# A change to a kernel

A Trainium2 kernel in raw Bass. Each change is traced through the code before it is run; then its result is given, and at the end why.

## The inputs

From the reference program:

~~~python
kernel_name = 'mk_early_fusion_d1_tok_img1024_r4_a8685e'
~~~

The reference program's inputs, by name, type and shape:

~~~text
x: float32 [8, 256, 64, 2]
txt: float32 [8, 512, 256]
L0_tok_log_dt: float32 [256]
L0_tok_inv_A_real: float32 [256, 64]
L0_tok_A_imag: float32 [256, 64]
L0_tok_B_ri: float32 [256, 64, 2]
L0_attn_Wq: float32 [256, 1024]
L0_attn_Wk: float32 [256, 256]
L0_attn_Wv: float32 [256, 256]
L0_attn_Wo: float32 [1024, 256]
L0_ffn_Wr: float32 [256, 8]
L0_ffn_br: float32 [8]
L0_ffn_W1: float32 [8, 256, 512]
L0_ffn_b1: float32 [8, 512]
L0_ffn_W2: float32 [8, 512, 256]
L0_ffn_b2: float32 [8, 256]
~~~

## The kernel

This version passes the check below. Parts that the changes do not touch are left out, as marked.

~~~python
import math
from contextlib import ExitStack
import numpy as np
import concourse.bass as bass
from concourse import mybir
P = 128
NB, SEQ, D = 8, 768, 256
IMG, TXT = 256, 512
NS = 64
HEADS, KV, DH = 16, 4, 64
GH = HEADS // KV
TT = SEQ // P
IT = IMG // P
KC = D // P
TOK = NB * SEQ
# ... lines 16 to 21 stand in the diff
NT = TOK * TOPK // P + NE
F32 = mybir.dt.float32
F32R = mybir.dt.float32r
I32 = mybir.dt.int32
# ... lines 26 to 29 left out
def hold(eng, sem, value):
    eng.wait_ge(sem, value)
    eng.nop(nofuse=True)
class Tally:
    def __init__(self, eng, sem, base=0):
        self.eng, self.sem, self.base, self.n = eng, sem, base, 0
    def mark(self, ins):
        self.n += 1
        ins.then_inc(self.sem, 1)
# ... lines 39 to 45 stand in the diff
    SL = 16
    LOG2E, MAGIC = 1.4426950408889634, 12582912.0
    LN2HI, LN2LO = 0.693359375, -2.12194440e-4
    with ExitStack() as ctx:
        def sb(name, shape, dt=F32):
            return ctx.enter_context(nc.sbuf_tensor(name, shape, dt))
        logdt, dt = sb("logdt", [P, HH]), sb("dt", [P, HH])
        inva, aim = sb("inva", [P, HH, NS]), sb("aim", [P, HH, NS])
# ... lines 54 to 68 left out
        ps = ctx.enter_context(nc.psum_tensor("ps_v", [P, 8, 512], F32))
# ... lines 70 to 73 left out
        stored = sem("v_stored")
        id_ready = sem("v_id_ready")
        with nc.Block() as block:
            @block.sync
            def _(sp):
                sp.dma_start(logdt[:], io["log_dt"].rearrange("(a p) -> p a", p=P), allow_slow_non_contiguous=True).then_inc(loaded_a, 16)
                sp.dma_start(inva[:], io["inv_A_real"].rearrange("(a p) n -> p a n", p=P)).then_inc(loaded_a, 16)
                sp.dma_start(aim[:], io["A_imag"].rearrange("(a p) n -> p a n", p=P)).then_inc(loaded_a, 16)
# ... lines 82 to 87 stand in the diff
                    for j in range(4):
                        for c in range(NB):
# ... lines 90 to 95 stand in the diff
                pool.wait_ge(id_ready, 1)
                pool.affine_select(out=ident[:], in_=ident[:], compare_op=ALU.not_equal, fill=1.0, base=0,
                                   pattern=[[-1, P]], channel_multiplier=1).then_inc(id_ready, 1)
            @block.scalar
            def _(act):
                act.wait_ge(loaded_a, 64)
                act.activation(nat[0][:], inva[:].rearrange("p a n -> p (a n)"), ACT.Exp).then_inc(exp_done, 1)
                for q in range(4):
                    act.wait_ge(tr_c, q + 1)
                    act.activation(ct[:].rearrange("p c r h -> p (c r h)")[:, 512 * q:512 * q + 512], ps[:, 1 + q], ACT.Copy).then_inc(ct_ready, 1)
                for q in range(8):
                    act.wait_ge(bank_full, q + 1)
                    act.activation(kt[:, 8 * q:8 * q + 8, :], ps[:, q].rearrange("p (q b) -> p q b", b=BN), ACT.Copy).then_inc(bank_out, 1)
            @block.tensor
            def _(pe):
# ... lines 111 to 136 left out
            def _(v):
# ... lines 138 to 202 left out
                for c in range(NB):
                    cr, ci = over(ct[:, c, 0], AN), over(ct[:, c, 1], AN)
                    mark(v.tensor_tensor(t1, bare[:], cr, ALU.mult))
                    mark(v.tensor_tensor(t2, baim[:], ci, ALU.mult))
                    mark(v.tensor_tensor(t3, bare[:], ci, ALU.mult))
                    link(v.scalar_tensor_tensor(out=t4, in0=baim[:], scalar=-1.0, in1=cr, op0=ALU.mult, op1=ALU.mult))
# ... lines 209 to 308 stand in the diff
    CT = HALF // P
    GRP = 2 * CT
    NG = STEPS // GRP
    RING = 4
    HL = 2 * DH
    HH = DH // 2
# ... lines 315 to 323 stand in the diff
    ROTS = [PAIRS, PAIRS, PAIRS + [("k", 0), ("k", 1)], PAIRS]
# ... lines 325 to 337 stand in the diff
        qp, kp = sb("a_qp", [P, 2, 2, SEQ], F32R), sb("a_kp", [P, 2, 2, SEQ], F32R)
        qT = sb("a_qT", [P, 2, GH, SEQ], F32R)
        kT = sb("a_kT", [P, 2, 2, SEQ], F32R)
        vraw, val = sb("a_vraw", [P, TT, KV * DH]), sb("a_val", [P, 2, TT, DH])
        nmax, rsum, inv = sb("a_nmax", [P, RING]), sb("a_rsum", [P, RING]), sb("a_inv", [P, RING])
        prob = sb("a_prob", [P, RING, SEQ])
        probT = sb("a_probT", [P, 2, TT, 2, HALF])
        oT = sb("a_oT", [P, 2, HALF])
        S = ctx.enter_context(nc.psum_tensor("ps_s", [P, 2, 2, 512], F32))
# ... lines 347 to 353 stand in the diff
        t_done, probT_ready, pv_done, o_out = sem("a_t_done"), sem("a_probT_ready"), sem("a_pv_done"), sem("a_o_out")
        o_stored = [sem(f"a_o_stored{q}") for q in range(2)]
        def wait(eng, s, value):
            if not isinstance(value, int) or value > 0:
                eng.wait_ge(s, value)
        def loop(eng, iteration, drain):
            for g in range(KV):
                iteration(0, g)
            with eng.Fori(1, NB - 1) as b:
                for g in range(KV):
                    iteration(b, g)
            for g in range(KV):
                iteration(NB - 1, g)
# ... lines 367 to 373 stand in the diff
            if last_batch(b) and g == KV - 1:
                return []
            rows = USES[g][:len(Q_USES)] if last_batch(b) else USES[g]
            return [(use_no(b, g, n), s, job, c, h, rot_no(b, g, n // 2), n // 2 + sum(len(u) for u in ROTS[:g])) for n, (s, job, c, h) in enumerate(rows)]
        def rots(b, g):
            if last_batch(b) and g == KV - 1:
                return []
            rows = PAIRS if last_batch(b) else ROTS[g]
            return [(rot_no(b, g, n), n + sum(len(u) for u in ROTS[:g]), ROT_AT[job, c], job, c, use_no(b, g, 2 * n + 2)) for n, (job, c) in enumerate(rows)]
        def real(i, n):
            return n >= 0 or not (isinstance(i, int) and i == 0)
        last_batch = lambda b: isinstance(b, int) and b == NB - 1
        last_it = lambda i: isinstance(i, int) and i == NIT - 1
        def where(s):
            s %= STEPS
            return (s // GRP) % 2, (s % GRP) // 2, s % 2, s // GRP // 2
# ... lines 390 to 405 stand in the diff
                            for h in range(2):
                                at = DH * (x ^ w) + HH * h
                                sp.dma_start(kT[at:at + HH, par, w, :].bitcast(F32), kp[HH * g:HH * g + HH, x, h, :].bitcast(F32)).then_inc(k_in[par], 16)
                def move_q(par, rot):
                    sp.wait_ge(dve, rot * LINKS + LINKS)
                    for x in range(2):
                        for h in range(2):
                            at = DH * x + HH * h
                            for j in range(GH):
                                sp.dma_start(qT[at:at + HH, par, j, :].bitcast(F32), qp[HH * j:HH * j + HH, x, h, :].bitcast(F32)).then_inc(q_in[par], 16)
                def iteration(b, g):
                    i, par = b * KV + g, g % 2
# ... lines 418 to 432 stand in the diff
                move_q(0, len(FIRST_ROTS) - 1)
                loop(sp, iteration, None)
            @block.tensor
# ... lines 436 to 442 stand in the diff
                                last = pe.matmul(X[:, KV * DH * t:KV * DH * (t + 1)], xn[:, k, tok], wv[:, k, :], start=(k == 0), stop=(k == KC - 1))
                    else:
                        for k in range(KC):
                            w = wq[:, k, h, P * g:P * g + P] if job == "q" else wk[:, k, h, :]
                            last = pe.matmul(X[:, 0:HALF], w, xn[:, k, HALF * c:HALF * c + HALF], start=(k == 0), stop=(k == KC - 1))
                    last.then_inc(x_done, 1)
                def scores(b, g, s):
# ... lines 450 to 454 left out
                    wait(pe, exp_ready, i * STEPS + s - 1)
# ... lines 456 to 460 left out
                def turn_probs(i, s):
                    pe.wait_ge(norm_ready, i * STEPS + s + 1)
                    for half in range(2):
                        wait(pe, probT_ready, (i * STEPS + s) * 2 - 1 + half)
# ... lines 465 to 468 left out
                def values(i, par, g, kt):
                    if g == 0 and kt == 0:
                        pe.wait_ge(v_ready, i + 1)
                    if kt == 0:
                        pe.wait_ge(probT_ready, (i * NG + g) * 2 * GRP + 2 * GRP)
                        wait(pe, o_out, i * NG + g)
# ... lines 475 to 485 left out
                def iteration(b, g):
                    i, par = b * KV + g, g % 2
                    now = {s: rest for rest in uses(b, g) for s in (rest[1],)}
                    for s in range(STEPS):
                        scores(b, g, s)
                        if s in now:
# ... lines 492 to 506 stand in the diff
            @block.scalar
# ... lines 508 to 514 stand in the diff
                    else:
                        if h == 0 and not (isinstance(rot, int) and rot < 2):
                            act.wait_ge(dve, (rot - 2) * LINKS + 4)
                        out = act.activation(raw[:, at % 2, h, :], X[:, 0:HALF], ACT.Copy)
                    out.then_inc(x_out, 1)
                def exps(i, s):
                    act.wait_ge(max_ready, i * STEPS + s + 1)
                    wait(act, t_done, (i * STEPS + s - RING + 1) * 2)
# ... lines 523 to 525 left out
                def copy_probT(i, s):
                    hp, t, j, c = where(s)
                    g = s // GRP
                    if s % GRP == 0:
                        wait(act, pv_done, i * NG + g - 1)
                    for half in range(2):
                        act.wait_ge(t_done, (i * STEPS + s) * 2 + half + 1)
                        act.activation(probT[:, g % 2, CT * half:CT * half + CT, j, P * t:P * t + P],
                                       T[:, half, 0:HALF].rearrange("p (k q) -> p k q", k=CT), ACT.Copy).then_inc(probT_ready, 1)
                def copy_o(i, g):
                    act.wait_ge(pv_done, i * NG + g + 1)
                    wait(act, o_stored[g % 2], (i * (NG // 2) + g // 2) * 16)
                    act.activation(oT[:, g % 2, :], O[:, 0:HALF], ACT.Copy).then_inc(o_out, 1)
                def store_o(i, g):
                    act.wait_ge(o_out, i * NG + g + 1)
                    it, gg = (i, g) if g >= 0 else (i - 1, g + NG)
                    act.dma_start(oT_d[it][:, gg % 2, HALF * (gg // 2):HALF * (gg // 2) + HALF], oT[:, g % 2, :]).then_inc(o_stored[g % 2], 16)
# ... lines 543 to 551 left out
                def iteration(b, g):
                    i = b * KV + g
                    now = {s: rest for rest in uses(b, g) for s in (rest[1],)}
                    for s in range(STEPS):
                        if real(i, s - 1):
                            exps(i, s - 1)
                        if s in now:
                            n, _, job, c, h, rot, at = now[s]
                            evacuate(n, job, c, h, rot, at, b + 1)
                        back(i, s)
                def drain():
                    exps(NIT - 1, STEPS - 1)
                    for s in range(STEPS, STEPS + LAG + GRP + 2):
                        back(NIT - 1, s)
# ... lines 566 to 572 stand in the diff
            def _(pool):
                with pool.Fori(0, NIT * STEPS // RING) as k:
                    for s in range(RING):
                        hold(pool, inv_ready, k * RING + s + 1)
                        pool.tensor_scalar(prob[:, s, :], prob[:, s, :], inv[:, s:s + 1], 1.0, ALU.mult, ALU.mult).then_inc(norm_ready, 1)
            @block.vector
            def _(v):
                def rotate(rot, at, job, c, part, made, free):
# ... lines 581 to 587 left out
                    if part == 0:
                        wait(v, dve, k.base)
                        v.wait_ge(x_out, made)
# ... lines 591 to 597 left out
                    v.wait_ge(dve, k.base + k.n)
                    if part == 2:
                        k.mark(v.tensor_tensor(out[0], prod[:, 0, :], prod[:, 1, :], ALU.subtract))
                        k.mark(v.tensor_tensor(out[1], prod[:, 2, :], prod[:, 3, :], ALU.add))
                    if part == 3:
                        if free:
                            v.wait_ge(*free)
                        for h in range(2):
                            k.mark(v.tensor_copy(parts[:, 0, h, tok], out[h]))
# ... lines 607 to 612 stand in the diff
                def maxima(i, s):
                    v.wait_ge(scores_ready, i * STEPS + s + 1)
                    v.tensor_reduce(nmax[:, s % RING:s % RING + 1], S[:, s % 2, :, 0:HALF], AX.XY, ALU.max, negate=True).then_inc(max_ready, 1)
                def invert(i, s):
                    v.wait_ge(exp_ready, i * STEPS + s + 1)
                    v.reciprocal(inv[:, s % RING:s % RING + 1], rsum[:, s % RING:s % RING + 1]).then_inc(inv_ready, 1)
                def iteration(b, g):
                    i, par = b * KV + g, g % 2
                    moved = {"q": (q_in[par], (b * 2 + (g // 2 + 1)) * (Q_MOVES * 16)), "k": (k_in[1], (b * 2 + 2) * (K_MOVES * 16))}
                    for s in range(STEPS):
                        maxima(i, s)
                        if real(i, s - 1):
                            invert(i, s - 1)
# ... lines 626 to 639 stand in the diff
    w1, w2, b1, b2 = weights
    with ExitStack() as ctx:
        def sb(name, shape, dt=F32):
            return ctx.enter_context(nc.sbuf_tensor(name, shape, dt))
        wo = sb("r_wo", [P, KV * 2, D])
        wr, br = sb("r_wr", [P, KC, NE]), sb("r_br", [P, NE])
# ... lines 646 to 648 left out
        st, mv = sb("r_st", [P, TT, 6]), sb("r_mv", [P, TT, 2])
        ve, sd, y, y2, rstd = (sb(f"r_s{n}", [P, TT]) for n in range(5))
        xn = sb("r_xn", [P, 2, TT, D])
# ... lines 652 to 666 left out
        w_in, const = sem("r_w_in"), sem("r_const")
        h_in = [sem(f"r_h_in{q}") for q in range(2)]
        oT_in = [sem(f"r_oT_in{q}") for q in range(3)]
        oT_free, h1_ready, var_ready, sd_ready, xn_ready = (sem(f"r_{n}") for n in ("oT_free", "h1_ready", "var_ready", "sd_ready", "xn_ready"))
        rstd_ready, run_ready, xn_free = sem("r_rstd_ready"), sem("r_run_ready"), sem("r_xn_free")
        tr_done, xT_ready, lg_done = sem("r_tr_done"), sem("r_xT_ready"), sem("r_lg_done")
        mask_ready, count_done, gap_ready, ex_ready, idx_ready = (sem(f"r_{n}") for n in ("mask_ready", "count_done", "gap_ready", "ex_ready", "idx_ready"))
        table_dve, table_ready, zeroed = (sem(f"r_{n}") for n in ("table_dve", "table_ready", "zeroed"))
        norm_dve, pick_dve, place_dve = sem("r_norm_dve"), sem("r_pick_dve"), sem("r_place_dve")
# ... lines 676 to 686 left out
        with nc.Block() as block:
            @block.sync
            def _(sp):
                sp.dma_start(wo[:], io["Wo"].rearrange("(k p) n -> p k n", p=P)).then_inc(w_in, 16)
                sp.dma_start(wr[:], io["Wr"].rearrange("(k p) n -> p k n", p=P)).then_inc(w_in, 16)
                sp.dma_start(br[:], io["br"].unsqueeze(0).to_broadcast([P, NE])).then_inc(w_in, 16)
                oT_b = oT_d.rearrange("(b g) p h s -> b p g h s", g=KV)
                sp.nop().then_inc(oT_free, 3)
                def load(b):
                    for t in range(TT):
                        sp.wait_ge(oT_free, b * TT + t + 1)
                        for g in range(KV):
                            sp.dma_start(oT[:, t % 3, g], oT_b[b][:, g, :, P * t:P * t + P]).then_inc(oT_in[t % 3], 16)
                load(0)
                sp.dma_start(w1[:], io["W1"].rearrange("e (c p) f -> p e c f", p=P)).then_inc(weights_in, 16)
                load(1)
                sp.dma_start(b1[:], io["b1"].unsqueeze(0).to_broadcast([P, NE, FF])).then_inc(weights_in, 16)
                load(2)
                sp.dma_start(w2[:], io["W2"].rearrange("e (c p) f -> p e c f", p=P)).then_inc(weights_in, 16)
                load(3)
                sp.dma_start(b2[:], io["b2"].unsqueeze(0).to_broadcast([P, NE, D])).then_inc(weights_in, 16)
# ... lines 708 to 718 left out
            def _(pool):
                pool.memset(ones[:], 1.0).then_inc(const, 1)
                pool.wait_ge(const, 1)
                pool.affine_select(out=below[:], in_=ones[:], compare_op=ALU.is_gt, fill=0.0, base=0,
                                   pattern=[[1, P]], channel_multiplier=-1).then_inc(const, 1)
                pool.iota(eight[:], [[1, NE]], base=0, channel_multiplier=0, allow_small_or_imprecise_dtypes=True).then_inc(const, 1)
                pool.iota(base[:], [[STRIDE, NE]], base=0, channel_multiplier=0, allow_small_or_imprecise_dtypes=True).then_inc(const, 1)
                pool.iota(tile_no[:], [[1, NT]], base=0, channel_multiplier=0, allow_small_or_imprecise_dtypes=True).then_inc(const, 1)
                pool.memset(zeros[:], 0.0).then_inc(const, 1)
                pool.nop().then_inc(xn_free, 2)
                with pool.Fori(0, NB // 2) as k:
                    for q in range(2):
                        hold(pool, idx_ready, k * 2 + q + 2)
                        for t in range(TT):
                            for e in range(TOPK):
                                pool.indirect_dma_start(out=xs_d, out_offset=bass.IndirectOffsetOnAxis(ap=idx[:, q, e, t:t + 1], axis=0),
                                                        in_=xn[:, q, t, :], in_offset=None).then_inc(scattered[q], 16)
                        pool.wait_ge(scattered[q], k * (TT * TOPK * 16) + TT * TOPK * 16)
                        pool.nop().then_inc(xn_free, 1)
            @block.tensor
            def _(pe):
                def project(b, t):
                    pe.wait_ge(oT_in[t % 3], b * (TT // 3 * KV * 16) + (t // 3 + 1) * KV * 16)
# ... lines 742 to 745 left out
                def turn(b, q):
                    pe.wait_ge(xn_ready, b + 1)
                    for n in range(3):
# ... lines 749 to 751 left out
                        last.then_inc(tr_done, 1)
# ... lines 753 to 782 left out
            def _(act):
# ... lines 784 to 793 left out
                def load(b, q):
                    act.dma_start(h1[:, b, 0:IT, :], img_d[b].rearrange("(t p) d -> p t d", p=P)).then_inc(h_in[q], 16)
                    act.dma_start(h1[:, b, IT:TT, :], io["txt"][b].rearrange("(t p) d -> p t d", p=P)).then_inc(h_in[q], 16)
# ... lines 797 to 810 left out
            def _(v):
                def add(b, q, t):
# ... lines 813 to 820 left out
                def norm(b, q):
                    k = Tally(v, norm_dve, b * NORM)
                    k.n = TT
                    hold(v, norm_dve, k.base + k.n)
                    for t in range(TT):
                        k.mark(v.bn_aggr(mv[:, t, :], st[:, t, :]))
                    v.wait_ge(norm_dve, k.base + k.n)
                    v.tensor_scalar(ve[:], mv[:, :, 1], EPS, None, ALU.add).then_inc(var_ready, 1)
                    v.wait_ge(sd_ready, b + 1)
                    k.link(v.reciprocal(y[:], sd[:]))
                    k.link(v.tensor_tensor(y2[:], y[:], y[:], ALU.mult))
                    k.link(v.tensor_tensor(y2[:], y2[:], ve[:], ALU.mult))
                    k.link(v.tensor_scalar(y2[:], y2[:], -0.5, 1.5, ALU.mult, ALU.add))
                    assert k.n == NORM
                    v.tensor_tensor(rstd[:], y[:], y2[:], ALU.mult).then_inc(rstd_ready, 1)
                    v.wait_ge(rstd_ready, b + 1)
                    v.wait_ge(xn_free, b + 1)
                    for t in range(TT):
                        last = v.tensor_scalar(xn[:, q, t, :], h1[:, b, t, :], mv[:, t, 0:1], rstd[:, t:t + 1], ALU.subtract, ALU.mult)
                    last.then_inc(xn_ready, 1)
# ... lines 841 to 903 left out
    last = sb("t_last", [P, 1])
    jr, e, start, ind = (sb(f"t_{x}", [P, NT]) for x in ("jr", "e", "start", "ind"))
    k = Tally(v, dve)
    link, mark = k.link, k.mark
# ... lines 908 to 923 left out
        link(v.scalar_tensor_tensor(out=start[:], in0=ind[:], scalar=cnt[:, x:x + 1], in1=start[:], op0=ALU.mult, op1=ALU.add))
# ... lines 925 to 928 left out
def experts(nc, sem, ident, xs_d, ys_d, exp_i, src_i, pos, move, weights):
    RING = 4
    w1, w2, b1, b2 = weights
    with ExitStack() as ctx:
        def sb(name, shape, dt=F32):
            return ctx.enter_context(nc.sbuf_tensor(name, shape, dt))
        x, xT = sb("e_x", [P, RING, D]), sb("e_xT", [P, 2, D])
        h, hT, y = sb("e_h", [P, 2, FF]), sb("e_hT", [P, 2, FF]), sb("e_y", [P, RING, D])
        X = ctx.enter_context(nc.psum_tensor("ps_ex", [P, 2, 512], F32))
# ... lines 938 to 940 left out
        x_in = [sem(f"e_x_in{q}") for q in range(RING)]
        xt_done, xT_ready, h_done, h_ready, ht_done, hT_ready, y_done, y_ready = (
            sem(f"e_{n}") for n in ("xt_done", "xT_ready", "h_done", "h_ready", "ht_done", "hT_ready", "y_done", "y_ready"))
        stored = [sem(f"e_stored{q}") for q in range(RING)]
        def wait(eng, s, value):
            if not isinstance(value, int) or value > 0:
                eng.wait_ge(s, value)
# ... lines 948 to 963 left out
        with nc.Block() as block:
            @block.sync
            def _(sp):
                def load(j, n):
                    row = sp.value_load(at(src_i, j), min_val=0, max_val=SLOTS - P)
                    sp.dma_start(x[:, n, :], xs_d[bass.ds(row, P), :]).then_inc(x_in[n], 16)
                for n in range(RING):
                    load(n, n)
                def tile(j, n):
                    if more(j, RING):
                        sp.wait_ge(xt_done, j + 1)
                        load(j + RING, n)
                loop(sp, tile)
            @block.tensor
            def _(pe):
# ... lines 979 to 991 left out
                def turn_h(j, q):
                    pe.wait_ge(h_ready, j + 1)
                    wait(pe, hT_ready, j - 1)
# ... lines 995 to 997 left out
                def down(j, q, ex):
                    pe.wait_ge(hT_ready, j + 1)
                    wait(pe, y_ready, j - 1)
# ... lines 1001 to 1017 left out
            def _(act):
                def copy_x(j, q):
                    act.wait_ge(xt_done, j + 1)
                    wait(act, h_done, j - 1)
                    act.activation(xT[:, q, :], X[:, q, 0:D], ACT.Copy).then_inc(xT_ready, 1)
                def relu_h(j, q):
                    act.wait_ge(ht_done, j + 1)
                    wait(act, y_done, j - 1)
                    act.activation(hT[:, q, :], HT[:, q, :], ACT.Relu).then_inc(hT_ready, 1)
                def store(j, n):
                    act.wait_ge(y_ready, j + 1)
                    act.dma_start(ys_d[j], y[:, n, :]).then_inc(stored[n], 16)
                def tile(j, n):
                    q = n % 2
                    if more(j, 1):
                        copy_x(j + 1, 1 - q)
                    relu_h(j, q)
                    if not (isinstance(j, int) and j < 2):
                        store(j - 2, (n - 2) % RING)
                copy_x(0, 0)
                loop(act, tile)
                for n in (2, 3):
                    store(NT - RING + n, n)
                for n in range(RING):
                    act.wait_ge(stored[n], NT // RING * 16)
            @block.vector
            def _(v):
                def bias_h(j, q):
                    ex = v.value_load(at(exp_i, j), min_val=0, max_val=NE - 1)
                    v.wait_ge(h_done, j + 1)
                    wait(v, ht_done, j - 1)
                    v.tensor_tensor(h[:, q, :], H[:, q, :], b1[:, bass.ds(ex, 1), :].rearrange("p o f -> p (o f)"), ALU.add).then_inc(h_ready, 1)
                def bias_y(j, n):
# ... lines 1051 to 1053 left out
                    wait(v, stored[n], (j >> 2) * 16)
                    v.tensor_tensor(y[:, n, :], Y[:, q, 0:D], b2[:, bass.ds(ex, 1), :].rearrange("p o f -> p (o f)"), ALU.add).then_inc(y_ready, 1)
# ... lines 1056 to 1069 left out
def combine(nc, sem, ys_d, h1, pos, gate, out):
    with ExitStack() as ctx:
        def sb(name, shape, dt=F32):
            return ctx.enter_context(nc.sbuf_tensor(name, shape, dt))
# ... lines 1074 to 1076 left out
        part, res = sb("c_part", [P, TT, D]), sb("c_res", [P, 2, TT, D])
        idx_ready, gt_ready, part_ready, res_ready = (sem(f"c_{n}") for n in ("idx_ready", "gt_ready", "part_ready", "res_ready"))
        gathered = [sem(f"c_gathered{q}") for q in range(2)]
        stored = [sem(f"c_stored{q}") for q in range(2)]
        with nc.Block() as block:
            @block.vector
            def _(v):
# ... lines 1084 to 1086 left out
                def total(b, k, q):
# ... lines 1088 to 1094 left out
                    v.wait_ge(stored[q], k * 16 + 16)
# ... lines 1096 to 1109 left out
            def _(pool):
                with pool.Fori(0, NB // 2) as k:
                    for q in range(2):
                        hold(pool, idx_ready, k * 2 + q + 1)
                        for t in range(TT):
                            for e in range(TOPK):
                                pool.indirect_dma_start(out=yg[:, q, e, t, :], out_offset=None, in_=ys_d.rearrange("t p d -> (t p) d"),
                                                        in_offset=bass.IndirectOffsetOnAxis(ap=idx[:, q, e, t:t + 1], axis=0)).then_inc(gathered[q], 16)
            @block.sync
            def _(sp):
                for q in range(2):
                    sp.nop().then_inc(stored[q], 16)
                with sp.Fori(0, NB // 2) as k:
                    for q in range(2):
                        sp.wait_ge(res_ready, k * 2 + q + 1)
                        sp.dma_start(out[k * 2 + q].rearrange("(t p) d -> p t d", p=P), res[:, q]).then_inc(stored[q], 16)
                for q in range(2):
                    sp.wait_ge(stored[q], NB // 2 * 16 + 16)
def program(nc, x, txt, log_dt, inv_A_real, A_imag, B_ri, Wq, Wk, Wv, Wo, Wr, br, W1, b1, W2, b2, rotary, out):
# ... lines 1129 to 1135 stand in the diff
    with ExitStack() as ctx:
        def sb(name, shape, dt=F32):
            return ctx.enter_context(nc.sbuf_tensor(name, shape, dt))
# ... lines 1139 to 1147 stand in the diff
        run, base = sb("run", [P, NE]), sb("base", [P, NE])
        exp_i, src_i = sb("exp_i", [P, NT], I32), sb("src_i", [P, NT], I32)
        tail_i, move = sb("tail_i", [P, NE], I32), sb("move", [P, NE])
        with ExitStack() as held:
            def weight(name, shape):
                return held.enter_context(nc.sbuf_tensor(name, shape, F32))
            weights = (weight("ew1", [P, NE, KC, FF]), weight("ew2", [P, NE, FC, D]), weight("eb1", [P, NE, FF]), weight("eb2", [P, NE, D]))
            route(nc, sem, io, ident, img_d, oT_d, xs_d, h1, pos, gate, run, base, exp_i, src_i, tail_i, move, weights, sem("weights_in"))
            experts(nc, sem, ident, xs_d, ys_d, exp_i, src_i, pos, move, weights)
# ... lines 1157 to 1181 left out
~~~

## The check

Each version is built for the chip and then run in the instruction-level simulator with its race detector on. The run must end, and the outputs must be finite and agree with the reference within bounds. A version can fail by a data race, a semaphore race, a deadlock, NaN or inf, wrong values, a read of memory that it has not written, or a refusal by the build. The simulator fills memory that was never written with NaN and refuses most reads of bytes that still belong to an earlier tile.

## Change 1, to the kernel above

~~~diff
--- before.py
+++ after.py
@@ -16,6 +16,7 @@
 NE, FF, TOPK = 8, 512, 2
 FC = FF // P
 EPS = 1e-5
+LOADED = (5 * KC + 1) * 16
 NIT = NB * KV
 STRIDE = TOK + P
 SLOTS = NE * STRIDE
@@ -39,7 +40,7 @@
         return self.n
     def link(self, ins):
         self.eng.wait_ge(self.sem, self.base + self.mark(ins))
-def vandermonde(nc, sem, io, ident, img_d):
+def vandermonde(nc, sem, io, ident, img_d, table, wq, wk, wv, loaded):
     AN, BN = 4, 64
     GM = NB * AN
     HH = IMG // P
@@ -82,6 +83,15 @@
                 sp.dma_start(bri[:], io["B_ri"].rearrange("(a p) n r -> p a n r", p=P)).then_inc(loaded_a, 16)
                 for c in range(NB):
                     sp.dma_start(cnat[:, c], io["x"][c].rearrange("(a p) n r -> p a n r", p=P)).then_inc(loaded_c, 16)
+                for c in range(KC):
+                    rows = slice(P * c, P * c + P)
+                    sp.dma_start(wv[:, c], io["Wv"][rows]).then_inc(loaded, 16)
+                    for h in range(2):
+                        half = slice(DH // 2 * h, DH // 2 * (h + 1))
+                        for w, name in ((wk, "Wk"), (wq, "Wq")):
+                            sp.dma_start(w[:, c, h].rearrange("p (x d) -> p x d", d=DH // 2),
+                                         io[name][rows].rearrange("p (x d) -> p x d", d=DH)[:, :, half]).then_inc(loaded, 16)
+                sp.dma_start(table[:], io["rotary"]).then_inc(loaded, 16)
                 out = img_d.rearrange("c (q j) (a b) -> j c a q b", j=4, a=AN)
                 for hh in range(HH):
                     sp.wait_ge(bank_out, 4 * (hh + 1))
@@ -90,6 +100,7 @@
                             sp.dma_start(out[j, c][:, hh * 32:hh * 32 + 32, :],
                                          kt[32 * j + AN * c:32 * j + AN * (c + 1), hh * 32:hh * 32 + 32, :]).then_inc(stored, 16)
                 sp.wait_ge(stored, 16 * HH * 4 * NB)
+                sp.wait_ge(loaded, LOADED)
             @block.gpsimd
             def _(pool):
                 pool.memset(ident[:], 0.0).then_inc(id_ready, 1)
@@ -209,100 +220,7 @@
                     mark(v.tensor_tensor(gre[:, c], t1, t2, ALU.subtract))
                     v.tensor_tensor(gim[:, c], t4, t3, ALU.subtract).then_inc(g_ready, 1)
                     v.wait_ge(g_ready, c + 1)
-def norm_in(nc, sem, io, ident, img_d, xnT_d):
-    with ExitStack() as ctx:
-        def sb(name, shape, dt=F32):
-            return ctx.enter_context(nc.sbuf_tensor(name, shape, dt))
-        x = sb("n_x", [P, 2, TT, D])
-        st = sb("n_st", [P, TT, 6])
-        mv = sb("n_mv", [P, TT, 2])
-        ve, sd, y, y2 = (sb(f"n_s{n}", [P, TT]) for n in range(4))
-        rstd = sb("n_rstd", [P, TT])
-        xn = sb("n_xn", [P, 2, TT, D])
-        xt = sb("n_xt", [P, 2, KC, SEQ])
-        ps = ctx.enter_context(nc.psum_tensor("ps_n", [P, 2, 3, 512], F32))
-        x_in = [sem(f"n_x_in{q}") for q in range(2)]
-        xn_free, ps_free = sem("n_xn_free"), sem("n_ps_free")
-        dve, var_ready, sd_ready, xn_ready = sem("n_dve"), sem("n_var_ready"), sem("n_sd_ready"), sem("n_xn_ready")
-        tr_done, xt_ready = sem("n_tr_done"), sem("n_xt_ready")
-        stored = [sem(f"n_stored{q}") for q in range(2)]
-        LINKS = 2 * TT + 5
-        with nc.Block() as block:
-            @block.sync
-            def _(sp):
-                def load(b, q):
-                    sp.dma_start(x[:, q, 0:IT, :], img_d[b].rearrange("(t p) d -> p t d", p=P)).then_inc(x_in[q], 16)
-                    sp.dma_start(x[:, q, IT:TT, :], io["txt"][b].rearrange("(t p) d -> p t d", p=P)).then_inc(x_in[q], 16)
-                for q in range(2):
-                    sp.nop().then_inc(stored[q], 16)
-                    load(q, q)
-                with sp.Fori(1, NB // 2) as k:
-                    for q in range(2):
-                        sp.wait_ge(xn_ready, k * 2 + q - 1)
-                        load(k * 2 + q, q)
-            @block.vector
-            def _(v):
-                with v.Fori(0, NB // 2) as k:
-                    for q in range(2):
-                        b = k * 2 + q
-                        t = Tally(v, dve, b * LINKS)
-                        link, mark = t.link, t.mark
-                        hold(v, x_in[q], k * 32 + 32)
-                        for i in range(TT):
-                            mark(v.bn_stats(st[:, i, :], x[:, q, i, :]))
-                        hold(v, dve, t.base + t.n)
-                        for i in range(TT):
-                            mark(v.bn_aggr(mv[:, i, :], st[:, i, :]))
-                        v.wait_ge(dve, t.base + t.n)
-                        v.tensor_scalar(ve[:], mv[:, :, 1], EPS, None, ALU.add).then_inc(var_ready, 1)
-                        v.wait_ge(sd_ready, b + 1)
-                        link(v.reciprocal(y[:], sd[:]))
-                        link(v.tensor_tensor(y2[:], y[:], y[:], ALU.mult))
-                        link(v.tensor_tensor(y2[:], y2[:], ve[:], ALU.mult))
-                        link(v.tensor_scalar(y2[:], y2[:], -0.5, 1.5, ALU.mult, ALU.add))
-                        link(v.tensor_tensor(rstd[:], y[:], y2[:], ALU.mult))
-                        assert t.n == LINKS
-                        v.wait_ge(xn_free, b + 1)
-                        for i in range(TT):
-                            last = v.tensor_scalar(xn[:, q, i, :], x[:, q, i, :], mv[:, i, 0:1], rstd[:, i:i + 1], ALU.subtract, ALU.mult)
-                        last.then_inc(xn_ready, 1)
-            @block.tensor
-            def _(pe):
-                pe.nop().then_inc(xn_free, 2)
-                with pe.Fori(0, NB // 2) as k:
-                    for q in range(2):
-                        pe.wait_ge(xn_ready, k * 2 + q + 1)
-                        pe.wait_ge(ps_free, k * 2 + q + 1)
-                        for n in range(3):
-                            for m in range(4):
-                                c, i = (4 * n + m) // TT, (4 * n + m) % TT
-                                last = pe.transpose(ps[:, q, n, P * m:P * m + P], xn[:, q, i, P * c:P * c + P], ident[:])
-                            if n < 2:
-                                last.then_inc(tr_done, 1)
-                        last.then_inc(xn_free, 1)
-            @block.scalar
-            def _(act):
-                act.nop().then_inc(ps_free, 2)
-                with act.Fori(0, NB // 2) as k:
-                    for q in range(2):
-                        b = k * 2 + q
-                        act.wait_ge(var_ready, b + 1)
-                        act.activation(sd[:], ve[:], ACT.Sqrt).then_inc(sd_ready, 1)
-                        act.wait_ge(stored[q], k * 16 + 16)
-                        for n in range(3):
-                            if n < 2:
-                                act.wait_ge(tr_done, b * 2 + n + 1)
-                            else:
-                                act.wait_ge(xn_free, b + 3)
-                            out = act.activation(xt[:, q].rearrange("p c s -> p (c s)")[:, 512 * n:512 * n + 512], ps[:, q, n], ACT.Copy)
-                            if n < 2:
-                                out.then_inc(xt_ready, 1)
-                        out.then_inc(ps_free, 1)
-                        act.wait_ge(ps_free, b + 3)
-                        act.dma_start(xnT_d[b], xt[:, q]).then_inc(stored[q], 16)
-                for q in range(2):
-                    act.wait_ge(stored[q], 16 * (NB // 2) + 16)
-def attention(nc, sem, io, ident, xnT_d, oT_d):
+def attention(nc, sem, io, ident, img_d, oT_d, table, wq, wk, wv, loaded):
     LAG = 3
     STEPS = GH * TT
     HALF = SEQ // 2
@@ -315,9 +233,10 @@
     TURN = [(0, 0), (0, 1), (1, 0), (1, 1)]
     Q_USES = [(1 + 2 * n, "q", c, h) for n, (c, h) in enumerate(TURN)]
     K_USES = [(9 + 2 * n, "k", c, h) for n, (c, h) in enumerate(TURN)]
+    N_USES = [(9 + 2 * n, "n", n, 0) for n in range(3)]
     V_USES = [(9 + 2 * n, "v", n, 0) for n in range(TT // 2)]
-    USES = [Q_USES, Q_USES, Q_USES + K_USES, Q_USES + V_USES]
-    FIRST = V_USES + K_USES + Q_USES
+    USES = [Q_USES, Q_USES + N_USES, Q_USES + K_USES, Q_USES + V_USES]
+    FIRST = N_USES + V_USES + K_USES + Q_USES
     PER_BATCH = sum(len(u) for u in USES)
     ROT_AT = {("q", 0): 4, ("q", 1): 9, ("k", 0): 14, ("k", 1): 19}
     PAIRS = [("q", 0), ("q", 1)]
@@ -325,13 +244,15 @@
     FIRST_ROTS = [("k", 0), ("k", 1)] + PAIRS
     ROTS_BATCH = sum(len(u) for u in ROTS)
     LINKS = 10
+    NORM_AT = 14
+    NORMS = 2 * TT + 16
     VCOPY_AT = 22
     Q_MOVES, K_MOVES = 4 * GH, 8
     with ExitStack() as ctx:
         def sb(name, shape, dt=F32):
             return ctx.enter_context(nc.sbuf_tensor(name, shape, dt))
-        table = sb("a_table", [P, 2, 2, SEQ])
-        wq, wk, wv = sb("a_wq", [P, KC, 2, HEADS * HH]), sb("a_wk", [P, KC, 2, KV * HH]), sb("a_wv", [P, KC, KV * DH])
+        x, st, mv = sb("a_x", [P, TT, D]), sb("a_st", [P, TT, 6]), sb("a_mv", [P, TT, 2])
+        ve, y, y2 = sb("a_ve", [P, TT]), sb("a_y", [P, TT]), sb("a_y2", [P, TT])
         xnow, xnext = sb("a_xnow", [P, KC, SEQ]), sb("a_xnext", [P, KC, SEQ])
         raw = sb("a_raw", [P, 2, 2, HALF])
         prod = sb("a_prod", [P, 4, HALF])
@@ -347,7 +268,7 @@
         T = ctx.enter_context(nc.psum_tensor("ps_t", [P, 2, 512], F32))
         O = ctx.enter_context(nc.psum_tensor("ps_o", [P, 512], F32))
         X = ctx.enter_context(nc.psum_tensor("ps_x", [P, 512], F32))
-        tables_in, w_in, xnow_in, xnext_in = (sem(f"a_{n}_in") for n in ("tables", "w", "xnow", "xnext"))
+        xnow_in, x_in, norm_dve = sem("a_xnow_in"), sem("a_x_in"), sem("a_norm_dve")
         x_done, x_out, dve, v_ready = (sem(f"a_{n}") for n in ("x_done", "x_out", "dve", "v_ready"))
         q_in, k_in = ([sem(f"a_{n}_in{q}") for q in range(2)] for n in "qk")
         scores_ready, max_ready, exp_ready, inv_ready, norm_ready = (sem(f"a_{n}_ready") for n in ("scores", "max", "exp", "inv", "norm"))
@@ -367,7 +288,8 @@
             if drain:
                 drain()
         def use_no(b, g, n):
-            return b * PER_BATCH + (len(FIRST) + sum(len(u) for u in USES[:g]) + n)
+            before = g * len(Q_USES) if last_batch(b) else sum(len(u) for u in USES[:g])
+            return b * PER_BATCH + (len(FIRST) + before + n)
         def rot_no(b, g, n):
             return b * ROTS_BATCH + (len(FIRST_ROTS) + sum(len(u) for u in ROTS[:g]) + n)
         def uses(b, g):
@@ -390,16 +312,12 @@
         with nc.Block() as block:
             @block.sync
             def _(sp):
-                sp.dma_start(xnext[:], xnT_d[0]).then_inc(xnext_in, 16)
-                for c in range(KC):
-                    rows = slice(P * c, P * c + P)
-                    sp.dma_start(wv[:, c], io["Wv"][rows]).then_inc(w_in, 16)
-                    for h in range(2):
-                        half = slice(HH * h, HH * h + HH)
-                        sp.dma_start(wk[:, c, h].rearrange("p (x d) -> p x d", d=HH), io["Wk"][rows].rearrange("p (x d) -> p x d", d=DH)[:, :, half]).then_inc(w_in, 16)
-                        sp.dma_start(wq[:, c, h].rearrange("p (x d) -> p x d", d=HH), io["Wq"][rows].rearrange("p (x d) -> p x d", d=DH)[:, :, half]).then_inc(w_in, 16)
-                sp.dma_start(table[:], io["rotary"]).then_inc(tables_in, 16)
-                sp.dma_start(xnow[:], xnT_d[0]).then_inc(xnow_in, 16)
+                def load(b):
+                    sp.dma_start(x[:, 0:IT, :], img_d[b].rearrange("(t p) d -> p t d", p=P)).then_inc(x_in, 16)
+                    sp.dma_start(x[:, IT:TT, :], io["txt"][b].rearrange("(t p) d -> p t d", p=P)).then_inc(x_in, 16)
+                load(0)
+                sp.wait_ge(x_out, len(N_USES))
+                sp.dma_start(xnow[:], xnext[:]).then_inc(xnow_in, 16)
                 def move_k(par, g):
                     for w in range(2):
                         for x in range(2):
@@ -418,15 +336,14 @@
                     if last_batch(b) and g == KV - 1:
                         return
                     if g == 0 and not last_batch(b):
-                        sp.wait_ge(x_done, use_no(b, 0, 0))
-                        sp.dma_start(xnext[:], xnT_d[b + 1]).then_inc(xnext_in, 16)
+                        load(b + 1)
                     wait(sp, scores_ready, i * STEPS)
                     if g == KV - 1:
                         sp.wait_ge(dve, rot_no(b, g, 0) * LINKS)
                     move_k(1 - par, (g + 1) % KV)
                     if g == KV - 1:
                         sp.wait_ge(x_done, use_no(b, KV - 2, len(Q_USES)))
-                        sp.dma_start(xnow[:], xnT_d[b + 1]).then_inc(xnow_in, 16)
+                        sp.dma_start(xnow[:], xnext[:]).then_inc(xnow_in, 16)
                     move_q(1 - par, rot_no(b, g, 1))
                 sp.wait_ge(dve, 2 * LINKS)
                 move_k(0, 0)
@@ -436,7 +353,11 @@
             def _(pe):
                 def project(n, job, c, h, xn, g):
                     wait(pe, x_out, n)
-                    if job == "v":
+                    if job == "n":
+                        for m in range(4):
+                            k, t = (4 * c + m) // TT, (4 * c + m) % TT
+                            last = pe.transpose(X[:, P * m:P * m + P], x[:, t, P * k:P * k + P], ident[:])
+                    elif job == "v":
                         for t in range(2):
                             tok = slice(P * (2 * c + t), P * (2 * c + t) + P)
                             for k in range(KC):
@@ -492,15 +413,15 @@
                             n, _, job, c, h, _, _ = now[s]
                             if (g, s) == (0, Q_USES[0][0]):
                                 pe.wait_ge(xnow_in, b * 16 + 16)
-                            if (g, s) == (KV - 2, K_USES[0][0]):
-                                pe.wait_ge(xnext_in, b * 16 + 32)
+                            if (job, c) == ("n", 0):
+                                pe.wait_ge(norm_dve, b * NORMS + 2 * NORMS)
                             project(n, job, c, h, xnow if job == "q" and g < KV - 1 else xnext, (g + 1) % KV)
                         back(i, par, s)
                 def drain():
                     for s in range(STEPS, STEPS + LAG + GRP):
                         back(NIT - 1, 1, s)
-                pe.wait_ge(xnext_in, 16)
-                pe.wait_ge(w_in, 16 * 5 * KC)
+                pe.wait_ge(norm_dve, NORMS)
+                pe.wait_ge(loaded, LOADED)
                 for n, (_, job, c, h) in enumerate(FIRST):
                     project(n, job, c, h, xnext, 0)
                 loop(pe, iteration, drain)
@@ -508,7 +429,11 @@
             def _(act):
                 def evacuate(n, job, c, h, rot, at, b):
                     act.wait_ge(x_done, n + 1)
-                    if job == "v":
+                    if job == "n":
+                        if c == 0:
+                            wait(act, xnow_in, b * 16)
+                        out = act.activation(xnext[:].rearrange("p c s -> p (c s)")[:, 4 * P * c:4 * P * (c + 1)], X[:], ACT.Copy)
+                    elif job == "v":
                         if c == 0:
                             wait(act, v_ready, b * KV)
                         out = act.activation(vraw[:, 2 * c:2 * c + 2, :], X[:].rearrange("p (t d) -> p t d", t=2), ACT.Copy)
@@ -566,7 +491,7 @@
                     for q in range(2):
                         act.wait_ge(o_stored[q], NIT * NG // 2 * 16)
                 for n, (_, job, c, h) in enumerate(FIRST):
-                    rot = (n - len(V_USES)) // 2
+                    rot = (n - len(N_USES) - len(V_USES)) // 2
                     evacuate(n, job, c, h, rot, rot, 0)
                 loop(act, iteration, drain)
             @block.gpsimd
@@ -607,6 +532,36 @@
                     if part == 4:
                         for h in range(2):
                             k.mark(v.tensor_tensor(parts[:, 1, h, tok], out[h], parts[:, 0, h, tok].bitcast(F32), ALU.subtract))
+                def norm(n, part):
+                    k = Tally(v, norm_dve, n * NORMS)
+                    k.n = (0, TT // 2, TT, 2 * TT + 1, NORMS - 1, NORMS - 1)[part]
+                    link = k.link
+                    half = range(TT // 2 * (part % 2), TT // 2 * (part % 2 + 1))
+                    if part == 0:
+                        hold(v, x_in, n * 32 + 32)
+                    if part < 2:
+                        for t in half:
+                            k.mark(v.bn_stats(st[:, t, :], x[:, t, :]))
+                    elif part == 2:
+                        hold(v, norm_dve, k.base + k.n)
+                        for t in range(TT):
+                            k.mark(v.bn_aggr(mv[:, t, :], st[:, t, :]))
+                        v.wait_ge(norm_dve, k.base + k.n)
+                        link(v.tensor_scalar(ve[:], mv[:, :, 1], EPS, None, ALU.add))
+                    elif part == 3:
+                        link(v.tensor_scalar(y[:].bitcast(I32), ve[:].bitcast(I32), 1, None, ALU.arith_shift_right))
+                        link(v.tensor_scalar(y[:].bitcast(I32), y[:].bitcast(I32), -1.0, float(0x5f3759df), ALU.mult, ALU.add))
+                        for _ in range(3):
+                            link(v.tensor_tensor(y2[:], y[:], y[:], ALU.mult))
+                            link(v.tensor_tensor(y2[:], y2[:], ve[:], ALU.mult))
+                            link(v.tensor_scalar(y2[:], y2[:], -0.5, 1.5, ALU.mult, ALU.add))
+                            link(v.tensor_tensor(y[:], y[:], y2[:], ALU.mult))
+                        assert k.n == NORMS - 1, k.n
+                    else:
+                        for t in half:
+                            last = v.tensor_scalar(x[:, t, :], x[:, t, :], mv[:, t, 0:1], y[:, t:t + 1], ALU.subtract, ALU.mult)
+                        if part == 5:
+                            k.mark(last)
                 def copy_v(n, par, g):
                     wait(v, pv_done, (n - 1) * NG)
                     v.tensor_copy(val[:, par], vraw[:, :, DH * g:DH * g + DH]).then_inc(v_ready, 1)
@@ -626,14 +581,18 @@
                         for rot, at, first, job, c, made in rots(b, g):
                             if first <= s < first + 5:
                                 rotate(rot, at, job, c, s - first, made, moved[job] if c == 0 else None)
+                        if g == 0 and not last_batch(b) and NORM_AT <= s < NORM_AT + 6:
+                            norm(b + 1, s - NORM_AT)
                         if s == VCOPY_AT and not last_it(i):
                             if g == KV - 1:
                                 v.wait_ge(x_out, use_no(b + 1, 0, 0))
                             copy_v(i + 1, 1 - par, (g + 1) % KV)
-                v.wait_ge(tables_in, 16)
+                for part in range(6):
+                    norm(0, part)
+                v.wait_ge(loaded, LOADED)
                 for rot, (job, c) in enumerate(FIRST_ROTS):
                     for part in range(5):
-                        rotate(rot, rot, job, c, part, len(V_USES) + 2 * rot + 2, None)
+                        rotate(rot, rot, job, c, part, len(N_USES) + len(V_USES) + 2 * rot + 2, None)
                 copy_v(0, 0, 0)
                 loop(v, iteration, lambda: invert(NIT - 1, STEPS - 1))
 def route(nc, sem, io, ident, img_d, oT_d, xs_d, h1, pos, gate, run, base, exp_i, src_i, tail_i, move, weights, weights_in):
@@ -1129,7 +1088,6 @@
     io = dict(x=x, txt=txt, log_dt=log_dt, inv_A_real=inv_A_real, A_imag=A_imag, B_ri=B_ri, Wo=Wo, Wr=Wr, br=br,
               W1=W1, b1=b1, W2=W2, b2=b2, rotary=rotary, Wq=Wq, Wk=Wk, Wv=Wv)
     img_d = nc.dram_tensor("img_d", (NB, IMG, D), F32, kind="Internal").ap()
-    xnT_d = nc.dram_tensor("xnT_d", (NB, P, KC, SEQ), F32, kind="Internal").ap()
     oT_d = nc.dram_tensor("oT_d", (NIT, P, 2, SEQ), F32, kind="Internal").ap()
     xs_d = nc.dram_tensor("xs_d", (SLOTS, D), F32, kind="Internal").ap()
     ys_d = nc.dram_tensor("ys_d", (NT, P, D), F32, kind="Internal").ap()
@@ -1139,9 +1097,14 @@
         def sem(name):
             return ctx.enter_context(nc.semaphore(name))
         ident = sb("ident", [P, P])
-        vandermonde(nc, sem, io, ident, img_d)
-        norm_in(nc, sem, io, ident, img_d, xnT_d)
-        attention(nc, sem, io, ident, xnT_d, oT_d)
+        with ExitStack() as held:
+            def early(name, shape):
+                return held.enter_context(nc.sbuf_tensor(name, shape, F32))
+            table = early("table", [P, 2, 2, SEQ])
+            wq, wk, wv = early("wq", [P, KC, 2, HEADS * DH // 2]), early("wk", [P, KC, 2, KV * DH // 2]), early("wv", [P, KC, KV * DH])
+            loaded = sem("loaded")
+            vandermonde(nc, sem, io, ident, img_d, table, wq, wk, wv, loaded)
+            attention(nc, sem, io, ident, img_d, oT_d, table, wq, wk, wv, loaded)
         h1 = sb("h1", [P, NB, TT, D])
         pos = sb("pos", [P, NB, TOPK, TT], U32)
         gate = sb("gate", [P, NB, TOPK, TT])
~~~

### Trace

1. Hunks in order.
 - `LOADED = (5 * KC + 1) * 16`.
 - `vandermonde` gains `table, wq, wk, wv, loaded`, eleven SP loads and a closing wait.
 - `norm_in` goes, with its tensors, `ps_n`, semaphores and `xnT_d`.
 - `attention` gains `N_USES` (g=1, s=9, 11, 13), a longer `FIRST`, `NORMS`, and tensors `x, st, mv, ve, y, y2`.
 - Semaphores `tables_in, w_in, xnext_in` become `x_in, norm_dve, loaded`.
 - `use_no` gets a last-batch case.
 - SP loads `x` and copies `xnext` to `xnow`. PE transposes `x` into `X`. ACT evacuates to `xnext`. DVE gets `norm`.
 - `program` allocates the early tensors.

2. Constants: TT=6, STEPS=24, KC=2. USES lengths are 4, 7, 8, 7, so PER_BATCH=26; `FIRST` is 3+3+4+4=14. Loads on `loaded`: per c one wv and four wk/wq, so 10, plus the table: 11 x 16 = 176. LOADED = (10+1)*16 = 176. The three waits on it (SP, PE, DVE) all ask for the full total, so partial DMA counts cannot satisfy them. The slices with `DH // 2 * h` have the same shapes as the removed loads.

3. Space: attention in bytes per partition is ident 512, table and weights 24576, x 6144, small norm tensors about 264, xnow/xnext 12288, raw 6144, prod 6144, qp/kp 24576, qT 24576, kT 12288, vraw 6144, val 3072, prob 12288, probT 36864, oT 3072. That is about 179 KB, below the roughly 208 KiB which the Trainium skill's SBUF page gives as usable. Vandermonde grows by 24576; its total cannot be formed, since lines 54 to 68 are left out, but the printed buffers are small.

4. `norm` counts. Part 0 marks 3 (0 to 3). Part 1 starts at 3 and reaches 6. Part 2 starts at 6, holds for 6, marks 6 to 12, waits 12, links `ve` to 13. Part 3 starts at 2*TT+1=13; 2 + 3*4 = 14 links give 27 = NORMS-1, as asserted. Part 4 marks nothing and part 5 marks one: 28 = NORMS. Halves: parts 0 and 4 take tiles 0..2, parts 1 and 5 take 3..5.

5. Are scalar operands read stale on DVE? The Vector page says its DRAIN does not make a read-after-write safe. `mv` is closed by `v.wait_ge(norm_dve, k.base + k.n)`, and every `ve`, `y`, `y2` write by `link`. Part 4 therefore reads landed `mv` and `y`. The final mark is on the last of the FIFO's tensor_scalar instructions, and the six in-place writes touch separate tiles.

6. Arithmetic of the inverse root. The bits of `ve` are shifted right by 1 as int32, an operation which stays in raw bits. The second instruction computes -i + 0x5f3759df in fp32; values near 1.6e9 round by at most 64 units, a relative seed error near 1e-5. A seed error of about 3.4% falls to 0.17%, then 5e-6, then below fp32 rounding after three Newton steps. `y2 = 1.5 - 0.5*ve*y*y` is the right factor. An int32 `tensor_scalar` with one raw and one arithmetic operation in separate instructions avoids mixing the modes.

7. Transposes: `k, t = (4*c+m)//TT, (4*c+m)%TT`, for c=1, m=2: k=1, t=0. The output lies at column 512+256=768 of flattened `xnext`, which is k=1, s=0. Four fp32 transposes fill 512 columns, one bank; nothing accumulates. `project` waits `x_out >= n` before reuse of `X`, and ACT waits `x_done >= n+1`.

8. First pass. SP `load(0)` gives x_in=32; DVE holds 32; norm_dve=28; PE waits 28 and 176. Uses 0..2 are "n"; use 3 (v) waits x_out 3, so `xnext` is complete before its first matmul. ACT's `rot=(n-6)//2` gives 0,0,1,1,2,2,3,3 for n=6..13. Rotation 0 waits `x_out >= 8`, covering uses 6 and 7. SP waits x_out 3 before copying to `xnow`.

9. Does `load(b + 1)` at (b,0), which has lost its x_done wait, overwrite `x` under PE? For b=0, SP has passed `x_out >= 3`, later than all transposes. For b=3, SP at (2,3) waited `x_done >= use_no(2,2,4)` = 52+14+11+4 = 81. The "n" uses at (2,1) are 52+14+4+4 = 74..76, so they are complete. That wait closes the reuse, and the in-place DVE writes precede those transposes through norm_dve.

10. x_in values: norm(b+1) holds (b+1)*32+32; after load(b+1) the total is (b+2)*32, equal. The next load follows PE work that itself followed this hold, so no increments mix. PE's `b*NORMS + 2*NORMS` equals the end of norm(b+1), reached at (b,0), s=19, before (b,1), s=9.

11. Could ACT overwrite `xnext` during the copy to `xnow`? At (b,1) the argument is b+1, so `wait(act, xnow_in, (b+1)*16)`. Copies issued by then: one early plus b, equal. In the other direction, the copy at (b,3) follows x_done 81 in batch 2; PE's use 80 had waited x_out 80, hence all three evacuations 74..76. Older PE reads of `xnext` are covered by ACT's in-order `x_done`. `xnow` readers run through (b,2) q uses, at most number 80, covered by the same wait. PE at (7,0) asks 128; eight copies give 128.

12. Last batch, b=7: `uses` gives four rows each for g=0..2, numbered from 196, 200, 204. `before = g*4` matches, whereas the plain sum would have skipped three at g=2. `b` in the middle loop is not an int, so the full rows and full sums agree. `use_no(b+1,0,0)` has before=0 either way. Rotation numbering does not change.

13. Cycle check: DVE norm needs `load(b+1)`, which SP issues after `move_q` at (b-1,3), waiting on rotations finished by s=13 there. The SP copy needs only earlier x_done. No arrow returns to PE at (b,1).

14. Names: `move_k` and `move_q` bind `x` only inside themselves, so `load` sees the tensor. `img_d` is fully stored before the block ends. `table` and the weights stay held through attention.

15. Every examined order is closed. The riskiest access is the reload of `x` without its own wait; `sp.wait_ge(x_done, use_no(b, KV - 2, len(Q_USES)))` closes it. The remaining doubt is the builder's handling of the int32 shift and the unseen space in vandermonde. The forecast is a pass.

Verdict before the run: it passes the check (chance of passing: 84 in 100).

### Result

The version passed the check.

## Why change 1 passed

A near version deadlocked:

~~~text
DeadlockException: Deadlock detected!
simulate(): machine quiescent with 19 timeline(s) still parked — deadlock:
  Core 0: PE waits for ACT, ACT waits for PE.
  The program has branches, so an instruction said to be still to come may never run.
  Core 0: PE is stuck at I-6348 (Matmult, kernel.py:367): a_x_out (Sem118) is 204 and must be >= 207. ACT I-10329 (Activation, kernel.py:442) would add 1, but comes 1 instruction after I-10328, where ACT is stuck; 3 more instructions would add to it.
  Core 0: ACT is stuck at I-10328 (EventSemaphore, just 
~~~

From that version to this one:

~~~diff
--- before.py
+++ after.py
@@ -289,5 +289,6 @@
                 drain()
         def use_no(b, g, n):
-            return b * PER_BATCH + (len(FIRST) + sum(len(u) for u in USES[:g]) + n)
+            before = g * len(Q_USES) if last_batch(b) else sum(len(u) for u in USES[:g])
+            return b * PER_BATCH + (len(FIRST) + before + n)
         def rot_no(b, g, n):
             return b * ROTS_BATCH + (len(FIRST_ROTS) + sum(len(u) for u in ROTS[:g]) + n)
~~~

The easiest place to break was the numbering of uses in the last batch. `PER_BATCH` is now 26 because `USES[1]` is `Q_USES + N_USES`, but `uses` keeps only `USES[g][:len(Q_USES)]` rows when `last_batch(b)` holds. The number is also a semaphore target: `wait(pe, x_out, n)` in `project` and `act.wait_ge(x_done, n + 1)` in `evacuate`.

`FIRST` gives 14 uses and seven batches give 182, so batch 7 starts at 196. Its g=0 and g=1 make four each, so the first use of g=2 must be 204. The line `before = g * len(Q_USES) if last_batch(b) else ...` gives 8 and therefore 204.

The near version adds 4 + 7 = 11 and gives 207. Its message matches: `a_x_out` "is 204 and must be >= 207". PE waits for evacuations that no earlier use produces. ACT is parked before its next activation; the message is cut off there, but likely at `x_done` >= 208, which PE has yet to add to.

The old sum was safe before this change. `USES[0]` and `USES[1]` were both `Q_USES`, and the last batch's g=3 returns an empty list. The rule comes from the code: a use's number, used as a wait target, must equal the increments really made by the uses before it.

The trace in hindsight. The forecast was right. Step 12 decided it: starts 196, 200 and 204, and a plain sum that "would have skipped three at g=2", exactly the 204 against 207 of the near run. Steps 9 to 11 recount correctly and close the reuse of `x`, `xnext` and `xnow`.

Step 13 is false where it says "The SP copy needs only earlier x_done". The first copy waits `x_out` at 3, and the copy at g=3 also stands behind the SP waits on `scores_ready` and `dve`; none of these forms a cycle.

Step 3 guessed about vandermonde's space with lines 54 to 68 left out. The pass settles that space and the build's acceptance of the int32 shift, the two doubts of step 15. The chip was not run.

To carry over. When uses are added to one group of a numbered schedule whose last batch drops them, recount each later number in that batch against the increments actually made, since the numbers serve as wait targets.
